# A change to a kernel

A Trainium2 kernel in raw Bass. Each change is traced through the code before it is run; then its result is given, and at the end why.

## The inputs

From the reference program:

~~~python
kernel_name = 'mk_flamingo_gated_d1_seqx_r4_9f9e9b'
~~~

The reference program's inputs, by name, type and shape:

~~~text
x: float32 [4, 1024, 256]
ctx_1024: float32 [4, 154, 256]
g_xattn: float32 [1]
g_ffn: float32 [1]
L0_xattn_Wq: float32 [256, 256]
L0_xattn_bq: float32 [256]
L0_xattn_Wk: float32 [256, 256]
L0_xattn_bk: float32 [256]
L0_xattn_Wv: float32 [256, 256]
L0_xattn_bv: float32 [256]
L0_xattn_Wo: float32 [256, 256]
L0_xattn_bo: float32 [256]
L0_ffn_W1: float32 [256, 1024]
L0_ffn_b1: float32 [1024]
L0_ffn_A1: float32 [3, 256, 8]
L0_ffn_B1: float32 [3, 8, 1024]
L0_ffn_R1: float32 [256, 3]
L0_ffn_W2: float32 [1024, 256]
L0_ffn_b2: float32 [256]
L0_ffn_A2: float32 [3, 1024, 8]
L0_ffn_B2: float32 [3, 8, 256]
L0_ffn_R2: float32 [1024, 3]
~~~

## The kernel

This version passes the check below. Parts that the changes do not touch are left out, as marked.

~~~python
from contextlib import ExitStack
import numpy as np
import concourse.bass as bass
from concourse import mybir
F32 = mybir.dt.float32
F32R = mybir.dt.float32r
ACT = mybir.ActivationFunctionType
ALU = mybir.AluOpType
AX = mybir.AxisListType
B, T, E, S, H = 4, 1024, 256, 154, 16
D = E // H
HID, NE, R = 1024, 3, 8
P = 128
CH = 512
UB = T // CH
TT = CH // P
FT = E // P
HT = HID // P
NG = H // 2
NQ = H // 4
SR = S - P
ZC = 28
# ... lines 23 to 30 stand in the diff
class Count:
    def __init__(self, sem, per):
        self.sem, self.per = sem, per
    def at(self, n, k=None):
        return self.per * n + (self.per if k is None else k)
def build(nc, x, ctx_in, wq, wkv, wo, w1, w2, a1, lora, tables, turns, out):
    with ExitStack() as stack:
        def sb(name, shape, dt=F32):
            return stack.enter_context(nc.sbuf_tensor(name, shape, dt))
        def count(name, per):
            return Count(stack.enter_context(nc.semaphore(name)), per)
# ... lines 42 to 49 left out
        heads_t = sb("heads_t", [P, NQ, 16, 32])
        o_t = heads_t[:, :, :, :].rearrange("p (f g) c r -> p f g (c r)", g=2)
        qT = sb("qT", [P, NG, CH], F32R)
        max_t = sb("max_t", [P, TT, 2, H // 2], F32R)
        max_f = split[0:H // 2, NQ * 512:].rearrange("p (f t) -> p f t", f=2)
        probs = sb("probs", [P, 8, CH])
# ... lines 56 to 60 left out
        h_hi = sb("h_hi", [P, HT, CH], F32R)
        h_lo = sb("h_lo", [P, HT, CH], F32R)
# ... lines 63 to 67 left out
        w2_hi, w2_lo = (sb(f"w2_{n}", [P, HT, W2N], F32R) for n in ("hi", "lo"))
        lora_sb = sb("lora_sb", [LR, HID + E], F32R)
        km = sb("km", [P, NG, 2, S], F32R)
        kr = sb("kr", [P, 2, 5 * P], F32R)
# ... lines 72 to 78 stand in the diff
        turn = sb("turn", [P, UB, 2, CH])
        ident_r = sb("ident_r", [P, P], F32R)
# ... lines 81 to 106 left out
        sin_k = cols(2 * D).rearrange("p (a r) -> p a r", a=2)
        bk_b, bv_b, bo_b = cols(E), cols(E), cols(E)
        g_b, mask, bq_c = cols(2), cols(2), cols(2)
        psX = stack.enter_context(nc.psum_tensor("psX", [P, 4, CH], F32))
        psF = stack.enter_context(nc.psum_tensor("psF", [P, 3, CH], F32))
        psO = stack.enter_context(nc.psum_tensor("psO", [P, CH], F32))
        def pv_bank(g):
            return psF[:, g // 2, :] if g % 2 else psO[:, :]
        def hidden_bank(d, m):
# ... lines 116 to 122 stand in the diff
            if d is LAST - 1 and k == 3:
                return psX[:, 2, :]
            return psF[:, F_OF_K[k], :]
# ... lines 126 to 135 left out
        const_v = count("const_v", 1)
# ... lines 137 to 143 left out
        xb_ready = count("xb_ready", 1)
        xT_ps, xT_lo_s = count("xT_ps", FT), count("xT_lo_s", FT)
# ... lines 146 to 152 stand in the diff
        maxT_s, max_rows = ([count(f"{n}{f}", per) for f in range(2)] for n, per in (("maxT_s", 1), ("max_rows", 32)))
        sc_ps, sc_exp = count("sc_ps", 10), count("sc_exp", 10)
        pv_ps, pv_t = count("pv_ps", NQ), count("pv_t", NQ)
        den_inv, o_norm = count("den_inv", 2), count("o_norm", 2)
        o_back, o_hi, o_lo = count("o_back", 2), count("o_hi", 2), count("o_lo", 2)
# ... lines 158 to 164 stand in the diff
        y_ps, y_out, stored = count("y_ps", TT), count("y_out", TT), count("stored", 16)
        ctxT_ps, ctxT_s = count("ctxT_ps", 1), count("ctxT_s", 1)
        k_ps, k_evac = count("k_ps", 1), count("k_evac", 2)
        v_ps, v_evac = count("v_ps", 1), count("v_evac", 5)
        k_rot, k_split = count("k_rot", 4), count("k_split", 2)
# ... lines 170 to 172 left out
        q6, q7 = probs[:, 6, :], probs[:, 7, :]
# ... lines 174 to 185 left out
        def low_args(n):
            hi, lo = halves[n]
# ... lines 188 to 196 stand in the diff
            sp.dma_start(x_ln[:, :, :], x_d[0, 0]).then_inc(x_loaded.sem, 16)
            def stage(n, src):
                sp.dma_start(staged[n], src).then_inc(w_loaded[n].sem, 16)
            stage("wq", wq)
            sp.dma_start(turn[:, 0], turns[0]).then_inc(turn_loaded.sem, 16)
            sp.dma_start(tab[:, :], tables).then_inc(tab_loaded.sem, 16)
            sp.dma_start(ctx_0[:, 0, :], ctx_in[0, 0:P]).then_inc(ctx_loaded.sem, 16)
            sp.dma_start(ctx_0[0:SR, 1, :], ctx_in[0, P:S]).then_inc(ctx_loaded.sem, 16)
            stage("w1", w1)
            sp.dma_start(wkv_sb[:, :, :], wkv.rearrange("(f p) n -> p f n", p=P)).then_inc(wkv_loaded.sem, 16)
            stage("wo", wo)
            sp.dma_start(a1_sb[:, :, :], a1.rearrange("p (f z) -> p f z", f=FT)).then_inc(a1_loaded.sem, 16)
            stage("lora1", lora[:, 0:HID])
            stage("lora2", lora[:, HID:HID + E])
# ... lines 211 to 223 stand in the diff
                    for hh in range(2):
                        sp.dma_start(qT[HR * hh + KM:HR * hh + KM + 1, 4 * f:4 * f + 4, :].bitcast(F32),
                                     max_f[4 * hh:4 * hh + 4, f, :].bitcast(F32)).then_inc(max_rows[f].sem, 16)
            sp.wait_ge(const_v.sem, 1)
            rows_of_queries(0)
            sp.wait_ge(w_lo["w1"].sem, 1)
            stage("w2a", w2[:, 0:n_w2])
            sp.wait_ge(w_lo["wq"].sem, 1)
            stage("w2b", w2[:, n_w2:n_w2 + W2N])
            sp.dma_start(turn[:, 1], turns[1]).then_inc(turn_loaded.sem, 16)
# ... lines 234 to 238 left out
        def _(pool):
# ... lines 240 to 249 left out
            def rstd(which, agg, eps_s, out_s, c):
                pool.wait_ge(agg.sem, agg.at(c))
                nc.gpsimd.tensor_tensor(ln_v[:, which, :], ln_m[:, which, :, 1], eps[:, :], ALU.add)
                nc.gpsimd.tensor_scalar(ln_n[:, which, :], ln_m[:, which, :, 0], -1.0, None,
                                        ALU.mult).then_inc(eps_s.sem, 1)
                pool.wait_ge(eps_s.sem, eps_s.at(c))
                nc.gpsimd.tensor_tensor(ln_r[:, which, :], ln_v[:, which, :], half[:, :],
                                        ALU.pow).then_inc(out_s.sem, 1)
# ... lines 258 to 263 stand in the diff
                    ins = nc.gpsimd.tensor_tensor(x1[:, u, k], x1[:, u, k], bo_b, ALU.add)
                ins.then_inc(xb_ready.sem, 1)
# ... lines 266 to 268 left out
            def step(b, u, first=False, last=False):
# ... lines 270 to 276 left out
                if not last:
                    rstd(0, ln1_agg, ln1_eps, ln1_rstd, c + 1)
# ... lines 279 to 284 stand in the diff
            pool.wait_ge(gbo_ready.sem, 1)
            step(0, 0, first=True)
# ... lines 287 to 291 left out
            step(B - 1, 1, last=True)
            rstd(1, ln2_agg, ln2_eps, ln2_rstd, 2 * B - 1)
        @block.scalar
        def _(act):
# ... lines 296 to 300 left out
            def heads_high(c, f2):
                act.wait_ge(o_back.sem, o_back.at(c, f2 + 1))
                copy(oT_hi[:, f2, :], o_t[:, f2, 1, :]).then_inc(o_hi.sem, 1)
            def store(b, u, e):
                act.wait_ge(y_out.sem, y_out.at(e))
                act.dma_start(out_d[b, u], x1[:, u]).then_inc(stored.sem, 16)
            def load(b, u, c):
                act.wait_ge(ln1_out.sem, ln1_out.at(c - 1))
                if u:
                    act.wait_ge(k_split.sem, k_split.at(b))
# ... lines 311 to 318 left out
            def load_ctx(b, c):
                act.wait_ge(ln1_out.sem, ln1_out.at(c + 1))
                act.dma_start(ctx_sb[:, 0, :], ctx_in[b, 0:P]).then_inc(ctx_loaded.sem, 16)
                act.dma_start(ctx_sb[0:SR, 1, :], ctx_in[b, P:S]).then_inc(ctx_loaded.sem, 16)
            def xT_high(c):
                act.wait_ge(xT_ps.sem, xT_ps.at(c, 1))
                copy(xT_hi[:, 0, :], psF[:, 1, :]).then_inc(xT_hi_a.sem, 1)
            def x2T_high(d, bank=2):
                for f in range(FT):
                    act.wait_ge(x2T_ps.sem, x2T_ps.at(d, f + 1))
                    copy(xT_hi[:, f, :], psX[:, bank + f, :]).then_inc(x2T_hi_s.sem, 1)
            def ctx_copy(b):
                act.wait_ge(ctxT_ps.sem, ctxT_ps.at(b))
                copy(ctxT[:, :, :], psF[:, CTX_BANK[b > 0], 0:2 * S].rearrange("p (f s) -> p f s", f=FT)).then_inc(ctxT_s.sem, 1)
            def normalise(which, src, c, rstd, done, free, tiles=range(TT)):
# ... lines 334 to 336 left out
                for k in tiles:
                    nc.scalar.activation(xn[:, k, :], src[:, k, :], ACT.Identity, bias=ln_b[:, which, k:k + 1],
                                         scale=ln_r[:, which, k:k + 1]).then_inc(done.sem, 1)
            def key_operands(b):
                act.wait_ge(km_ps.sem, km_ps.at(b, 2))
                for hh in range(2):
                    copy(km[:, 4:8, hh, 0:P], psX[:, 3, :].rearrange("p (g s) -> p g s", g=4),
                         scale=mask[:, hh:hh + 1]).then_inc(km_a.sem, 1)
# ... lines 345 to 348 left out
                copy(diagonal[0:HR, :, :, 0:SR], halves_r[0:HR]).then_inc(km_a.sem, 1)
                copy(diagonal[HR:P, :, 0:2, HR:HR + SR], halves_r[HR:P, :, 0:2]).then_inc(km_a.sem, 1)
                copy(kr[HR:P, :, 2 * P:2 * P + 320].rearrange("p r (c z) -> p r c z", z=P + 32)[:, :, :, 0:SR],
                     halves_r[HR:P, :, 2:4]).then_inc(km_a.sem, 1)
            def q_high(c, first):
                if not first:
                    act.wait_ge(pv_ps.sem, pv_ps.at(c - 1))
                for s in range(2):
                    act.wait_ge(q_rot.sem, q_rot.at(c, s + 1))
# ... lines 358 to 368 stand in the diff
            def gate2_exp(e, pr):
                act.wait_ge(g2_v.sem, g2_v.at(e, 8 * pr + 2))
# ... lines 371 to 381 left out
            def step(b, u, first=False, second=False, last=False):
                c = 2 * b + u
                d, e = c - 1, c - 2
# ... lines 385 to 395 stand in the diff
                    gate2_exp(e, 0)
                if full:
# ... lines 398 to 427 left out
                for i, (kind, n) in enumerate(SCORE_STEPS):
# ... lines 429 to 435 left out
                    nc.scalar.activation(dst, psX[:, 2 * (i % 2):2 * (i % 2) + 2, :], ACT.Exp).then_inc(sc_exp.sem, 1)
# ... lines 437 to 473 left out
            for pr in range(2):
                act.wait_ge(y_out.sem, y_out.at(d, 2 * pr + 2))
# ... lines 476 to 478 left out
        def _(dve):
# ... lines 480 to 492 left out
            def normalise2(d, u):
# ... lines 494 to 496 left out
                for k in (2, 3):
                    V.tensor_scalar(xn[:, k, :], x1[:, u, k, :], ln_m[:, 1, k, 0:1], ln_r[:, 1, k:k + 1],
                                    ALU.subtract, ALU.mult).then_inc(ln2_out_v.sem, 1)
            def gates_shift(v, n, i, K):
# ... lines 501 to 503 left out
                V.tensor_tensor(zsh[:, K], zc[:, K, NL:NL + NE],
                                zmax[:, K].unsqueeze(2).to_broadcast([P, nk, NE]), ALU.subtract).then_inc(v.sem, 1)
            def gates_weigh(v, e, n, i, K, e_done):
# ... lines 507 to 512 left out
                V.scalar_tensor_tensor(out=zw[:, K], in0=zex[:, K], scalar=1.0 / R,
                                       in1=zrec[:, K].unsqueeze(2).to_broadcast([P, nk, NE]),
                                       op0=ALU.mult, op1=ALU.mult).then_inc(v.sem, 1)
                dve.wait_ge(v.sem, v.at(n, i + 5))
                V.tensor_tensor(zg[:, K].rearrange("p k (e r) -> p (k e) r", r=R),
                                zc[:, K, 0:NL].rearrange("p k (e r) -> p k e r", r=R),
                                zw[:, K].unsqueeze(3).to_broadcast([P, nk, NE, R]),
                                ALU.mult).then_inc(v.sem, 1)
                dve.wait_ge(v.sem, v.at(n, i + 6))
                V.tensor_copy(zs[:, K].rearrange("p k (t r) -> p k t r", r=32)[:, :, 0::2, 0:NL],
                              zg[:, K].unsqueeze(2).to_broadcast([P, nk, 2, NL])).then_inc(v.sem, 1)
                dve.wait_ge(v.sem, v.at(n, i + 7))
                V.tensor_tensor(zs[:, K, 32:32 + NL], zg[:, K], zs[:, K, 0:NL].bitcast(F32),
                                ALU.subtract).then_inc(v.sem, 1)
            def residual(d, u):
                for j in range(2):
# ... lines 529 to 531 left out
                    V.scalar_tensor_tensor(out=x1[:, u, 2 * j:2 * j + 2, :],
                                           in0=psX[:, j, :].rearrange("p (k e) -> p k e", k=2),
                                           scalar=gate[:, 0:1], in1=x1[:, u, 2 * j:2 * j + 2, :],
                                           op0=ALU.mult, op1=ALU.add).then_inc(x1_s.sem, 1)
            def xT_split(c):
                dve.wait_ge(xT_ps.sem, xT_ps.at(c))
                V.tensor_copy(xT_hi[:, 1, :], psF[:, 2, :]).then_inc(xT_hi_v.sem, 1)
                for f, hi_s in enumerate((xT_hi_a, xT_hi_v)):
                    dve.wait_ge(hi_s.sem, hi_s.at(c))
                    V.tensor_tensor(xT_lo[:, f, :], psF[:, 1 + f, :], xT_hi[:, f, :].bitcast(F32),
                                    ALU.subtract).then_inc(xT_lo_s.sem, 1)
            def x2T_low(d, bank=2):
                for f in range(FT):
                    dve.wait_ge(x2T_hi_s.sem, x2T_hi_s.at(d, f + 1))
                    V.tensor_tensor(xT_lo[:, f, :], psX[:, bank + f, :], xT_hi[:, f, :].bitcast(F32),
                                    ALU.subtract).then_inc(x2T_lo_s.sem, 1)
            def q_products(c, u):
                dve.wait_ge(turn_loaded.sem, turn_loaded.at(u))
                for s in range(2):
                    dve.wait_ge(q_ps.sem, q_ps.at(c, s + 1))
                    for dst, w in ((q_c, s), (q_s, 1 - s)):
                        V.scalar_tensor_tensor(out=dst[:, w, :], in0=psX[:, s, :], scalar=bq_c[:, s:s + 1],
                                               in1=turn[:, u, w ^ s, :], op0=ALU.add, op1=ALU.mult).then_inc(q_prod.sem, 1)
            def q_turn(c):
# ... lines 556 to 563 stand in the diff
                dve.wait_ge(v_ps.sem, v_ps.at(b))
                V.tensor_tensor(v_sb[:, :, 0:D], psF[:, 2, 0:E].rearrange("p (h d) -> p h d", d=D),
                                bv_b.rearrange("p (h d) -> p h d", d=D), ALU.add).then_inc(v_evac.sem, 1)
                for j in range(4):
                    q = slice(32 * j, 32 * j + SR)
                    V.tensor_tensor(vr_sb[q, :, 32 * j:32 * j + D],
                                    psF[q, 2, E:2 * E].rearrange("p (g j d) -> p g j d", j=4, d=D)[:, :, j, :],
                                    bv_b[q, :].rearrange("p (g j d) -> p g j d", j=4, d=D)[:, :, j, :],
                                    ALU.add).then_inc(v_evac.sem, 1)
            def keys_bias(b):
                dve.wait_ge(k_ps.sem, k_ps.at(b))
                V.tensor_tensor(k_ev[:, 0, :], psF[:, 2, 0:E], bk_b, ALU.add).then_inc(k_evac.sem, 1)
                V.tensor_tensor(k_ev[0:SR, 1, :], psF[0:SR, 2, E:2 * E], bk_b[0:SR, :], ALU.add).then_inc(k_evac.sem, 1)
            def rotate_keys(b):
                dve.wait_ge(k_evac.sem, k_evac.at(b))
# ... lines 579 to 597 stand in the diff
                    V.tensor_scalar(km[:, 0:4, hh, 0:P], psX[:, 2, :].rearrange("p (g s) -> p g s", g=4),
                                    mask[:, hh:hh + 1], None, ALU.mult).then_inc(km_v.sem, 1)
                dve.wait_ge(km_a.sem, km_a.at(b))
                rest = psO[:, 0:NG * 32].rearrange("p (g s) -> p g s", g=NG)[:, :, 0:SR]
                for hh in range(2):
                    V.tensor_scalar(km[:, :, hh, P:S], rest, mask[:, hh:hh + 1], None, ALU.mult).then_inc(km_v.sem, 1)
            def h_low(d, m):
# ... lines 605 to 614 stand in the diff
            def copy_z2(d, k):
                n = (2, 3, 1, 4)[k] if d is LAST - 1 else (1, 2, 4, 3)[k] if d is LAST else k + 1
                dve.wait_ge(w2_ps.sem, w2_ps.at(d, n))
                z = psX[:, 2, 0:ZC] if d is LAST and k == 3 else out_bank(d, k)[:, E:W2N]
                V.tensor_copy(zc[:, k, 0:ZC], z).then_inc(g2_c.sem, 1)
            def gates2(d, pr):
                dve.wait_ge(g2_c.sem, g2_c.at(d, 3 if d is LAST - 1 and pr == 0 else 2 * pr + 2))
                K = slice(2 * pr, 2 * pr + 2)
                gates_shift(g2_v, d, 8 * pr, K)
                gates_weigh(g2_v, g2_e, d, 8 * pr, K, g2_e.at(d, pr + 1))
            def finish(d, u, k):
                dve.wait_ge(y_ps.sem, y_ps.at(d, k + 1))
                V.scalar_tensor_tensor(out=x1[:, u, k, :], in0=out_bank(d, k)[:, 0:E], scalar=gate[:, 1:2],
# ... lines 628 to 633 stand in the diff
                hv = heads_t[:, G2, :, :]
                packed = heads_t[:, 2 * f2, :, :].rearrange("p c (g d) -> p g c d", g=2)
# ... lines 636 to 638 left out
                V.tensor_tensor(packed, hv[:, :, :, 0:D], den[:, G2, :].unsqueeze(3).to_broadcast([P, 2, 16, D]),
                                ALU.mult).then_inc(o_norm.sem, 1)
# ... lines 641 to 643 left out
            def head_low(c, f2):
                dve.wait_ge(o_hi.sem, o_hi.at(c, f2 + 1))
                V.tensor_tensor(oT_lo[:, f2, :], o_t[:, f2, 1, :], oT_hi[:, f2, :].bitcast(F32),
                                ALU.subtract).then_inc(o_lo.sem, 1)
# ... lines 648 to 659 left out
            def step(b, u, first=False, second=False, last=False):
                c = 2 * b + u
                d, e = c - 1, c - 2
                full = not first and not second
                if first:
                    q_products(c, u)
                if first:
                    q_turn(c)
                    keys_bias(b)
# ... lines 669 to 682 stand in the diff
                elif u == 0:
                    values_bias(b)
# ... lines 685 to 710 left out
                if first:
                    for i in range(16):
                        reduce_max(c, i)
                        if i == 5:
                            ln1_stats(c + 1)
                else:
# ... lines 717 to 719 left out
                    gates1_weigh(d)
                    reduce_max(c, 0)
# ... lines 722 to 733 stand in the diff
                    xT_split(c + 1)
# ... lines 735 to 740 left out
                if u == 1 and not last:
# ... lines 742 to 749 stand in the diff
            V.memset(vr_sb[:, :, :], 0.0).then_inc(const_v.sem, 1)
            dve.wait_ge(const_p.sem, 5)
            V.tensor_copy(ident_r[:, :], ident_0).then_inc(const_v.sem, 1)
# ... lines 753 to 756 left out
            dve.wait_ge(const_v.sem, 6)
# ... lines 758 to 761 left out
            ins.then_inc(const_v.sem, 1)
            dve.wait_ge(gate_ready.sem, 1)
            V.tensor_scalar(bo_b, bo_b, gate[:, 0:1], None, ALU.mult).then_inc(gbo_ready.sem, 1)
# ... lines 765 to 806 left out
        def _(pe):
            mm = nc.tensor.matmul
            ident = ident_r[:, :].bitcast(F32)
            def tokens(k):
                return slice(P * k, P * k + P)
# ... lines 812 to 817 left out
            def transpose_x2(d, bank=2):
                for n, k in enumerate((0, 2, 1, 3)):
                    done = ln2_out_v if k >= 2 else ln2_out_a
                    pe.wait_ge(done.sem, done.at(d, k % 2 + 1))
# ... lines 822 to 835 left out
            def project_q(c, first):
                pe.wait_ge(xT_hi_a.sem, xT_hi_a.at(c))
                pe.wait_ge(xT_hi_v.sem, xT_hi_v.at(c))
                pe.wait_ge(xT_lo_s.sem, xT_lo_s.at(c))
                if first:
                    pe.wait_ge(w_lo["wq"].sem, 1)
                for s in range(2):
                    n = 0
                    for a, w in ((xT_hi, wq_hi), (xT_lo, wq_hi), (xT_hi, wq_lo)):
                        for f in range(FT):
                            ins = mm(psX[:, s, :], w[:, f, P * s:P * s + P], a[:, f, :], start=n == 0, stop=n == 5)
                            n += 1
                    ins.then_inc(q_ps.sem, 1)
            def project_out(d, c, second):
# ... lines 850 to 854 left out
                pe.wait_ge(o_lo.sem, o_lo.at(d))
# ... lines 856 to 879 left out
            def router1(d, second=False):
# ... lines 881 to 888 left out
                for a in (xT_hi, xT_lo):
                    for f in range(FT):
                        for k in range(TT):
                            z = psX[32 * k:32 * k + 32, 3, 0:P]
                            ins = mm(z, a1_sb[:, f, :], a[:, f, tokens(k)].bitcast(F32), start=n == 0, stop=n == 3)
                        n += 1
                ins.then_inc(z1_ps.sem, 1)
            def lora1_operand(d):
                pe.wait_ge(g1_v.sem, g1_v.at(d))
                o_ps = psO[0:LR, :].rearrange("r (j k p) -> r k j p", j=4, k=TT)
# ... lines 899 to 904 stand in the diff
                        pe.wait_ge(y_out.sem, y_out.at(d - 1, m - 1))
# ... lines 906 to 917 stand in the diff
                    mm(hidden_bank(d, m), w[:, f, P * m:P * m + P], a[:, f, :], start=n == 0, stop=False)
            def hidden_lora(d, m):
                if m == 0:
                    pe.wait_ge(z1T_s.sem, z1T_s.at(d))
                mm(hidden_bank(d, m), lora_sb[:, P * m:P * m + P], zT[:, :], start=False, stop=True).then_inc(w1_ps.sem, 1)
            def key_transposes(b):
                pe.wait_ge(k_split.sem, k_split.at(b))
                for g in range(NG):
                    ins = nc.tensor.transpose(psX[:, 2 + g // 4, tokens(g % 4)].bitcast(F32R), ks[:, 0, g, :], ident_r[:, :])
                    if g % 4 == 3:
                        ins.then_inc(km_ps.sem, 1)
                for g in range(NG):
# ... lines 930 to 958 stand in the diff
                if m1 == HT and not (k == 3 and d is LAST):
                    ins.then_inc(w2_ps.sem, 1)
            def last_routes():
                for m in range(HT):
                    for i, (a, w) in enumerate(((h_hi, w2_hi), (h_lo, w2_hi), (h_hi, w2_lo))):
                        ins = mm(psX[:, 2, 0:ZC], a[:, m, tokens(3)], w[:, m, E:W2N],
                                 start=m == 0 and i == 0, stop=m == HT - 1 and i == 2)
# ... lines 966 to 978 left out
            def max_transposed(c, half, first):
                pe.wait_ge(max_red.sem, max_red.at(c, 8 * half + 8))
# ... lines 981 to 987 left out
            def scores(c, i):
                if i < 2:
                    pe.wait_ge(max_red.sem, max_red.at(c, 15 + i))
                else:
                    pe.wait_ge(sc_exp.sem, sc_exp.at(c, i - 1))
                if i % 5 == 0:
                    pe.wait_ge(max_rows[i // 5].sem, max_rows[i // 5].at(c))
                kind, n = SCORE_STEPS[i]
# ... lines 996 to 1007 stand in the diff
            def values_rest(c, g, first, last):
                pe.wait_ge(sc_exp.sem, sc_exp.at(c, (1, 1, 6, 6)[g]))
                if g == 0:
                    pe.wait_ge(maxT_s[1].sem, maxT_s[1].at(c))
                    if first:
                        pe.wait_ge(const_v.sem, 7)
# ... lines 1014 to 1018 left out
            def values(c, part):
                pe.wait_ge(sc_exp.sem, sc_exp.at(c, (3, 5, 8, 10)[part]))
                for p in (2 * part, 2 * part + 1):
                    for hh in range(2):
                        g, j = 2 * (p // 4) + hh, (p + 2 * hh) % 4
                        ins = mm(pv_bank(g)[32 * j:32 * j + 32, :], v_sb[:, 4 * g + j, :], probs[:, 2 * (p % 4) + hh, :],
                                 start=False, stop=True)
                ins.then_inc(pv_ps.sem, 1)
            def step(b, u, first=False, second=False, last=False):
# ... lines 1028 to 1059 left out
                if first:
                    for i in range(16):
                        max_scores(c, i)
                        if i == 9:
                            max_transposed(c, 0, first)
                else:
                    transpose_x2(d)
                    if full:
                        out_tile(e, 3, HT - 2, HT)
# ... lines 1069 to 1106 stand in the diff
                scores(c, 3)
                values_rest(c, 1, first, last)
                scores(c, 4)
                values(c, 0)
                if u == 1 and not last:
# ... lines 1112 to 1116 left out
                if u == 1 and not last:
                    project_k(b + 1)
                if last:
                    out_tile(LAST - 1, 2, 3, 5)
                scores(c, 8)
                values_rest(c, 3, first, last)
                scores(c, 9)
                values_rest(c, 2, first, last)
# ... lines 1125 to 1133 stand in the diff
            step(0, 0, first=True)
            step(0, 1, second=True)
# ... lines 1136 to 1139 left out
            step(B - 1, 1, last=True)
            d, e = LAST, LAST - 1
# ... lines 1142 to 1168 left out
            out_tile(d, 2, 0, HT // 2)
            out_lora(d, 0)
            out_tile(d, 2, HT // 2, HT)
            out_tile(d, 3)
            lora2_operand(d, 1)
            out_lora(d, 1)
SCORE_STEPS = [("rest", 0), ("main", 0), ("main", 2), ("main", 4), ("main", 6),
# ... lines 1176 to 1181 stand in the diff
    f = np.float32
    base = (np.arange(0, D, 2, dtype=f) + f(0.4 * D)) / f(1.4 * D)
    inv = (f(1.0) / f(10000.0) ** (np.arange(D // 2, dtype=f) / f(D // 2))).astype(f)
    def cs(pos, down):
        pos = pos.astype(f)
        scale = (base[None, :] ** (pos[:, None] / f(E))).astype(f)
        if down:
            scale = (f(1.0) / scale).astype(f)
        ang = pos[:, None] * inv[None, :]
        c, s = np.cos(ang).astype(f) * scale, np.sin(ang).astype(f) * scale
        return np.concatenate([c, c], 1), np.concatenate([-s, s], 1)
    u, k, p = np.meshgrid(np.arange(UB), np.arange(TT), np.arange(P), indexing="ij")
    pos = (CH * u + TT * p + k).reshape(-1)
    dim = (np.arange(P) // NG) % (D // 2)
# ... lines 1196 to 1202 stand in the diff
def kernel(**inputs):
    import numpy as _np
    import concourse.bacc as _bacc
    from concourse.bass_utils import run_bass_kernel_spmd as _run
# ... lines 1207 to 1217 stand in the diff
        n = a.shape[1]
        return _np.concatenate([a.transpose(1, 0, 2).reshape(n, NL), r, _np.zeros((n, 1), r.dtype)], 1)
    a1 = lora_router(i["L0_ffn_A1"], i["L0_ffn_R1"])
    a1 = _np.concatenate([a1, _np.zeros((E, 32 - ZC), a1.dtype)], 1).reshape(FT, P, 32).transpose(1, 0, 2).reshape(P, -1)
    w2 = _np.concatenate([i["L0_ffn_W2"], lora_router(i["L0_ffn_A2"], i["L0_ffn_R2"])], 1)
    w2 = w2.reshape(HT, P, W2N).transpose(1, 0, 2).reshape(P, -1)
    lora = _np.zeros((LR, HID + E), _np.float32)
    lo = _np.concatenate([i["L0_ffn_B1"].reshape(NL, HID), i["L0_ffn_B2"].reshape(NL, E)], 1)
    bias = _np.concatenate([i["L0_ffn_b1"], i["L0_ffn_b2"]])
    for r in (0, 32, 64):
        lora[r:r + NL] = lo
    for r in (0, 64):
# ... lines 1230 to 1236 stand in the diff
              "lora": lora, "tables": tables, "turns": turns}
    arrays = {f"in_{n}_dram": _np.ascontiguousarray(a) for n, a in arrays.items()}
# ... lines 1239 to 1241 left out
    args.append(nc.dram_tensor("out_0_dram", (B, T, E), F32, kind="ExternalOutput").ap())
# ... lines 1243 to 1245 left out
~~~

## The check

Each version is built for the chip and then run in the instruction-level simulator with its race detector on. The run must end, and the outputs must be finite and agree with the reference within bounds. A version can fail by a data race, a semaphore race, a deadlock, NaN or inf, wrong values, a read of memory that it has not written, or a refusal by the build. The simulator fills memory that was never written with NaN and refuses most reads of bytes that still belong to an earlier tile.

## Change 1, to the kernel above

~~~diff
--- before.py
+++ after.py
@@ -23,8 +23,7 @@
 NL = NE * R
 W2N = E + ZC
 HR = 64
-KM = 3 * D
-KX = HR + KM
+KM = 6
 LR = 96
 EPS = 1e-5
 DSEL = 16
@@ -72,7 +71,7 @@
         v_sb = sb("v_sb", [P, H, 32])
         vr_sb = sb("vr_sb", [P, NQ, P])
         ks = sb("ks", [P, 2, NG, P], F32R)
-        zero = sb("zero", [NG, CH], F32R)
+        zero = sb("zero", [2 * NG, CH], F32R)
         ctx_sb, k_rc, k_ev, k_rs = x_ln[:, 0:2, :], x_ln[:, 0:2, :], x_ln[:, 2:4, :], xn[:, 0:2, :]
         ctxT = sb("ctxT", [P, FT, S])
         tab = sb("tab", [P, tables.shape[1]])
@@ -116,7 +115,7 @@
             if d is LAST:
                 return (psX[:, 0, :], psX[:, 1, :], psF[:, 0, :], psF[:, 1, :],
                         psF[:, 2, :], psX[:, 2, :], psX[:, 3, :], psX[:, 0, :])[m]
-            return psF[:, (m + 1) % 3, :]
+            return psX[:, 2, :] if m == 1 else psF[:, m % 3 if m else 1, :]
         def out_bank(d, k):
             if d is LAST:
                 return (psX[:, 1, :], psF[:, 0, :], psF[:, 1, :], psF[:, 2, :])[k]
@@ -146,7 +145,7 @@
         xT_hi_a, xT_hi_v = count("xT_hi_a", 1), count("xT_hi_v", 1)
         x2T_ps, x2T_hi_s, x2T_lo_s = count("x2T_ps", FT), count("x2T_hi_s", FT), count("x2T_lo_s", FT)
         q_ps, q_prod, q_rot = count("q_ps", 2), count("q_prod", 4), count("q_rot", 2)
-        q_hi, q_lo, q_rows = count("q_hi", 2), count("q_lo", 2), count("q_rows", 208)
+        q_hi, q_lo, q_rows = count("q_hi", 2), count("q_lo", 2), count("q_rows", 112)
         turn_loaded = count("turn_loaded", 16)
         max_ps, max_red = count("max_ps", TT * NG // 2), count("max_red", TT * NG // 2)
         maxT_ps = count("maxT_ps", 2)
@@ -158,7 +157,8 @@
         wo_ps, x1_s = count("wo_ps", 2), count("x1_s", 2)
         z1_ps, g1_v, g1_e = count("z1_ps", 1), count("g1_v", 9), count("g1_e", 1)
         z1T_ps, z1T_s = count("z1T_ps", 1), count("z1T_s", 1)
-        w1_ps, w1_hi_s, w1_lo_s = count("w1_ps", HT), count("h_hi_s", HT), count("h_lo_s", HT)
+        w1_ps, w1_hi_s = count("w1_ps", HT), count("h_hi_s", HT)
+        w1_lo_v, w1_lo_p, w1_f = (count(n, len(POOLED)) for n in ("h_lo_v", "h_lo_p", "h_f"))
         w2_ps = count("w2_ps", TT)
         g2_c, g2_v, g2_e = count("g2_c", TT), count("g2_v", 16), count("g2_e", 2)
         z2T_ps, z2T_s = count("z2T_ps", 2), count("z2T_s", 2)
@@ -188,9 +188,9 @@
             if n in ("lora1", "lora2"):
                 return dict(out=lo, in0=staged[n][64:LR, :], in1=hi[64:LR, :].bitcast(F32), op=ALU.subtract)
             return dict(out=lo, in0=staged[n], in1=hi.bitcast(F32), op=ALU.subtract)
-        def q_dst(hh, t, s):
-            r = HR * hh + D * t + D // 2 * s
-            return qT[r:r + D // 2, :, :].bitcast(F32)
+        def q_dst(t, s):
+            return qT[2 * t + s::8, :, :].bitcast(F32)
+        h_f = heads_t[:, :, :, :].rearrange("p a b c -> p a (b c)")
         block = stack.enter_context(nc.Block())
         @block.sync
         def _(sp):
@@ -211,13 +211,11 @@
             def rows_of_queries(c):
                 for s in range(2):
                     sp.wait_ge(q_hi.sem, q_hi.at(c, s + 1))
-                    for hh in range(2):
-                        sp.dma_start(q_dst(hh, 0, s), probs[64 * hh:64 * hh + 64, 4 + s, :]).then_inc(q_rows.sem, 16)
-                sp.dma_start(qT[KM:KM + 1, :, :].bitcast(F32), zero[:, :].bitcast(F32)).then_inc(q_rows.sem, 16)
+                    sp.dma_start(q_dst(0, s), probs[:, 4 + s, :]).then_inc(q_rows.sem, 16)
+                sp.dma_start(qT[KM::HR, :, :].bitcast(F32), zero[:, :].bitcast(F32)).then_inc(q_rows.sem, 16)
                 for s in range(2):
                     sp.wait_ge(q_lo.sem, q_lo.at(c, s + 1))
-                    for hh in range(2):
-                        sp.dma_start(q_dst(hh, 1, s), probs[64 * hh:64 * hh + 64, s, :]).then_inc(q_rows.sem, 16)
+                    sp.dma_start(q_dst(1, s), probs[:, s, :]).then_inc(q_rows.sem, 16)
             def rows_of_maxima(c):
                 for f in range(2):
                     sp.wait_ge(maxT_s[f].sem, maxT_s[f].at(c))
@@ -258,6 +256,11 @@
                 pool.wait_ge(out_s.sem, out_s.at(c, 1))
                 nc.gpsimd.tensor_tensor(ln_b[:, which, :], ln_n[:, which, :], ln_r[:, which, :],
                                         ALU.mult).then_inc(out_s.sem, 1)
+            def low_blocks(d):
+                for i, m in enumerate(POOLED):
+                    pool.wait_ge(w1_f.sem, w1_f.at(d, i + 1))
+                    nc.gpsimd.tensor_tensor(h_lo[:, m, :], h_f[:, i, :], h_hi[:, m, :].bitcast(F32),
+                                            ALU.subtract).then_inc(w1_lo_p.sem, 1)
             def residual_base(b, u):
                 pool.wait_ge(x1_loaded[u].sem, x1_loaded[u].at(b))
                 for k in range(TT):
@@ -279,6 +282,8 @@
                 if first:
                     stage_low("w2a")
                     stage_low("w2b")
+                else:
+                    low_blocks(c - 1)
                 residual_base(b, u)
             rstd(0, ln1_agg, ln1_eps, ln1_rstd, 0)
             stage_low("w1")
@@ -358,11 +363,15 @@
                     copy(qh[:, s, :], q_c[:, s, :]).then_inc(q_hi.sem, 1)
                 for s in range(2):
                     act.wait_ge(q_hi.sem, q_hi.at(c, s + 1))
-                    for hh in range(2):
-                        act.dma_start(q_dst(hh, 2, s), probs[64 * hh:64 * hh + 64, 4 + s, :]).then_inc(q_rows.sem, 16)
+                    act.dma_start(q_dst(2, s), probs[:, 4 + s, :]).then_inc(q_rows.sem, 16)
             def relu(d, m):
                 act.wait_ge(w1_ps.sem, w1_ps.at(d, m + 1))
                 nc.scalar.activation(h_hi[:, m, :], hidden_bank(d, m), ACT.Relu).then_inc(w1_hi_s.sem, 1)
+                if m in POOLED and d is not LAST:
+                    i = POOLED.index(m)
+                    if i == 0:
+                        act.wait_ge(o_lo.sem, o_lo.at(d))
+                    nc.scalar.activation(h_f[:, i, :], hidden_bank(d, m), ACT.Relu).then_inc(w1_f.sem, 1)
             def maxima_copy(c):
                 act.wait_ge(maxT_ps.sem, maxT_ps.at(c, 1))
                 copy(max_f[:, 0, :], psO[0:H // 2, :], scale=-1.0).then_inc(maxT_s[0].sem, 1)
@@ -385,11 +394,13 @@
                 full = not first and not second
                 if full and not last:
                     load(b + u, 1 - u, c + 1)
-                if not first:
+                if second:
                     heads_high(d, 1)
                 q_high(c, first)
                 if first:
                     load(0, 1, 1)
+                elif not second:
+                    heads_high(d, 1)
                 if u == 0:
                     key_operands(b)
                 if full:
@@ -556,8 +567,8 @@
                 dve.wait_ge(q_prod.sem, q_prod.at(c))
                 for s, op in enumerate((ALU.subtract, ALU.add)):
                     V.tensor_tensor(q_c[:, s, :], q_c[:, s, :], q_s[:, s, :], op).then_inc(q_rot.sem, 1)
-            def q_low(c):
-                for s in range(2):
+            def q_low(c, parts=range(2)):
+                for s in parts:
                     dve.wait_ge(q_hi.sem, q_hi.at(c, s + 1))
                     V.tensor_tensor(ql[:, s, :], q_c[:, s, :], qh[:, s, :].bitcast(F32), ALU.subtract).then_inc(q_lo.sem, 1)
             def values_bias(b):
@@ -579,19 +590,19 @@
                 V.tensor_tensor(k_rc.rearrange("p a (h r) -> p a h r", r=D), k_ev.rearrange("p a (h r) -> p a h r", r=D),
                                 cos_k.unsqueeze(2).to_broadcast([P, 2, H, D]), ALU.mult).then_inc(k_rot.sem, 1)
                 for a in range(2):
-                    V.tensor_tensor(k_rs[:, a, :].rearrange("p (h s r) -> p h s r", s=2, r=D // 2),
-                                    k_ev[:, a, :].rearrange("p (h s r) -> p h s r", s=2, r=D // 2)[:, :, ::-1, :],
-                                    sin_k[:, a, :].rearrange("p (s r) -> p s r", s=2).unsqueeze(1)
-                                    .to_broadcast([P, H, 2, D // 2]), ALU.mult).then_inc(k_rot.sem, 1)
+                    V.tensor_tensor(k_rs[:, a, :].rearrange("p (h r s) -> p h r s", s=2, r=D // 2),
+                                    k_ev[:, a, :].rearrange("p (h r s) -> p h r s", s=2, r=D // 2)[:, :, :, ::-1],
+                                    sin_k[:, a, :].rearrange("p (r s) -> p r s", s=2).unsqueeze(1)
+                                    .to_broadcast([P, H, D // 2, 2]), ALU.mult).then_inc(k_rot.sem, 1)
                 dve.wait_ge(k_rot.sem, k_rot.at(b, 3))
                 V.tensor_tensor(k_rc, k_rc, k_rs, ALU.add).then_inc(k_rot.sem, 1)
                 dve.wait_ge(k_rot.sem, k_rot.at(b, 4))
-                kf = k_rc.rearrange("p a (h r) -> p (a h) r", r=D)
-                kd = ks[:, :, :, :].rearrange("p a g (h r) -> p (a g h) r", h=2)
-                V.tensor_copy(kd[:, :, 0:2 * D].rearrange("p a (t r) -> p a t r", t=2),
-                              kf.unsqueeze(2).to_broadcast([P, 2 * H, 2, D])).then_inc(k_split.sem, 1)
+                kf = k_rc.rearrange("p a (q s) -> p (a q) s", s=2)
+                kd = ks[:, :, :, :].rearrange("p a g (r z) -> p (a g r) z", z=8)
+                V.tensor_copy(kd[:, :, 0:4].rearrange("p q (t s) -> p q t s", t=2),
+                              kf.unsqueeze(2).to_broadcast([P, H * D, 2, 2])).then_inc(k_split.sem, 1)
                 dve.wait_ge(k_split.sem, k_split.at(b, 1))
-                V.tensor_tensor(kd[:, :, 2 * D:KM], kf, kd[:, :, 0:D].bitcast(F32), ALU.subtract).then_inc(k_split.sem, 1)
+                V.tensor_tensor(kd[:, :, 4:6], kf, kd[:, :, 0:2].bitcast(F32), ALU.subtract).then_inc(k_split.sem, 1)
             def key_operands(b):
                 dve.wait_ge(km_ps.sem, km_ps.at(b, 1))
                 for hh in range(2):
@@ -605,10 +616,11 @@
                 dve.wait_ge(w1_hi_s.sem, w1_hi_s.at(d, m + 1))
                 V.scalar_tensor_tensor(out=h_lo[:, m, :], in0=hidden_bank(d, m), scalar=0.0,
                                        in1=h_hi[:, m, :].bitcast(F32), op0=ALU.max,
-                                       op1=ALU.subtract).then_inc(w1_lo_s.sem, 1)
-            def reduce_max(c, i):
+                                       op1=ALU.subtract).then_inc(w1_lo_v.sem, 1)
+            def reduce_max(c, n):
+                i = UNITS[n] if c else n
                 half, k, j = i // 8, i % 8 // 2, i % 2
-                dve.wait_ge(max_ps.sem, max_ps.at(c, i + 1))
+                dve.wait_ge(max_ps.sem, max_ps.at(c, n + 1))
                 V.tensor_reduce(max_t[:, k, half, :].rearrange("p (h g) -> p g h", h=2)[:, 2 * j:2 * j + 2, :],
                                 psX[:, 2 * j:2 * j + 2, 0:2 * S].rearrange("p g (h s) -> p g h s", h=2),
                                 AX.X, ALU.max).then_inc(max_red.sem, 1)
@@ -628,6 +640,8 @@
                                        in1=x1[:, u, k, :], op0=ALU.mult, op1=ALU.add).then_inc(y_out.sem, 1)
             def head_blocks(c, g):
                 dve.wait_ge(pv_ps.sem, pv_ps.at(c, 2 if g < 2 else 4))
+                if c:
+                    dve.wait_ge(w1_lo_p.sem, w1_lo_p.at(c - 1, g + 1))
                 V.transpose(heads_t[:, g, :, :].rearrange("p c r -> p (c r)"), pv_bank(g)).then_inc(pv_t.sem, 1)
             def head_norm(c, f2):
                 G2 = slice(2 * f2, 2 * f2 + 2)
@@ -669,14 +683,20 @@
                     q_low(c)
                     rotate_keys(b)
                 else:
+                    if not second:
+                        q_turn(c)
                     head_blocks(d, 2)
                     head_blocks(d, 3)
                     head_norm(d, 1)
                     head_back(d, 1)
-                    q_products(c, u)
-                    head_low(d, 1)
-                    q_turn(c)
-                    q_low(c)
+                    if second:
+                        q_turn(c)
+                        head_low(d, 1)
+                        q_low(c)
+                    else:
+                        q_low(c, (0,))
+                        head_low(d, 1)
+                        q_low(c, (1,))
                 if first:
                     key_operands(b)
                     values_bias(b)
@@ -722,12 +742,17 @@
                     if full:
                         finish(e, u, 3)
                     reduce_max(c, 1)
-                    for m in range(HT):
-                        if m < HT - 1:
-                            reduce_max(c, 2 * m + 2)
-                        h_low(d, m)
-                        if m < HT - 1:
-                            reduce_max(c, 2 * m + 3)
+                    h_low(d, 0)
+                    reduce_max(c, 2)
+                    h_low(d, 2)
+                    for n in range(3, 8):
+                        reduce_max(c, n)
+                    h_low(d, 4)
+                    for n in range(8, 12):
+                        reduce_max(c, n)
+                    h_low(d, 6)
+                    for n in range(12, 16):
+                        reduce_max(c, n)
                 dve.wait_ge(maxT_ps.sem, maxT_ps.at(c))
                 V.tensor_scalar(max_f[:, 1, :], psO[0:H // 2, :], -1.0, None, ALU.mult).then_inc(maxT_s[1].sem, 1)
                 if not last:
@@ -742,8 +767,10 @@
                     keys_bias(b + 1)
                     rotate_keys(b + 1)
                 head_low(c, 0)
+                if not last:
+                    q_products(c + 1, 1 - u)
             V.memset(zero[:, :].bitcast(F32), 0.0)
-            V.memset(qT[32:64, :, :].bitcast(F32), 0.0).then_inc(const_v.sem, 1)
+            V.memset(qT[:, :, :].bitcast(F32), 0.0).then_inc(const_v.sem, 1)
             V.memset(ks[:, :, :, :].bitcast(F32), 0.0).then_inc(const_v.sem, 1)
             V.memset(kr[:, :, :].bitcast(F32), 0.0).then_inc(const_v.sem, 1)
             V.memset(v_sb[:, :, :], 0.0).then_inc(const_v.sem, 1)
@@ -899,6 +926,12 @@
                 for k in range(TT):
                     ins = nc.tensor.transpose(o_ps[:, k].bitcast(F32R), zs[:, k, :], ident_r[:, :])
                 ins.then_inc(z1T_ps.sem, 1)
+            def block_taken(d, m):
+                done = w1_f if m in POOLED else w1_lo_v
+                pe.wait_ge(done.sem, done.at(d, m // 2 + 1))
+            def lows_done(d):
+                pe.wait_ge(w1_lo_v.sem, w1_lo_v.at(d))
+                pe.wait_ge(w1_lo_p.sem, w1_lo_p.at(d))
             def hidden_main(d, m, second=False, parts=(0, 1)):
                 if d is LAST:
                     if 2 <= m < 6:
@@ -906,12 +939,12 @@
                     elif m == 6:
                         pe.wait_ge(g1_v.sem, g1_v.at(d, 1))
                     elif m == 7:
-                        pe.wait_ge(w1_lo_s.sem, w1_lo_s.at(d, 1))
+                        pe.wait_ge(w1_lo_v.sem, w1_lo_v.at(d, 1))
                 elif parts[0] == 0:
-                    if m >= 3:
-                        pe.wait_ge(w1_lo_s.sem, w1_lo_s.at(d, m - 2))
-                    elif not second:
-                        pe.wait_ge(y_out.sem, y_out.at(d - 1, m + 2))
+                    if m >= 4:
+                        block_taken(d, m - 3 if m > 4 else 0)
+                    elif m != 1 and not second:
+                        pe.wait_ge(y_out.sem, y_out.at(d - 1, max(m + 1, 2)))
                 ops = [(a, w, f) for a, w in ((xT_hi, w1_hi), (xT_lo, w1_hi), (xT_hi, w1_lo)) for f in range(FT)]
                 for n in range(3 * parts[0], 3 * parts[-1] + 3):
                     a, w, f = ops[n]
@@ -930,29 +963,32 @@
                     ins = nc.tensor.transpose(psO[:, 32 * g:32 * g + SR].bitcast(F32R), ks[0:SR, 1, g, :],
                                               ident_r[0:SR, 0:SR])
                 ins.then_inc(km_ps.sem, 1)
-            def max_scores(c, i):
+            def max_scores(c, n):
+                i = UNITS[n] if c else n
                 half, k, j = i // 8, i % 8 // 2, i % 2
-                if i == 0:
+                before = [p for p in range(n) if (UNITS[p] if c else p) % 2 == j]
+                if n == 0:
                     pe.wait_ge(q_rows.sem, q_rows.at(c))
-                if i == 1 and c:
+                if before:
+                    pe.wait_ge(max_red.sem, max_red.at(c, before[-1] + 1))
+                elif j and c:
                     pe.wait_ge(g1_v.sem, g1_v.at(c - 1, 1))
-                if i >= 2:
-                    pe.wait_ge(max_red.sem, max_red.at(c, i - 1))
+                    block_taken(c - 1, 1)
                 for g in range(4 * half + 2 * j, 4 * half + 2 * j + 2):
-                    ins = mm(psX[:, g % 4, 0:2 * S].rearrange("p (h s) -> p h s", h=2), qT[0:KX, g, tokens(k)],
-                             km[0:KX, g, :, 0:S], start=True, stop=True)
+                    ins = mm(psX[:, g % 4, 0:2 * S].rearrange("p (h s) -> p h s", h=2), qT[:, g, tokens(k)],
+                             km[:, g, :, 0:S], start=True, stop=True)
                 ins.then_inc(max_ps.sem, 1)
             def out_tile(d, k, m0=0, m1=HT):
                 if k == 0 and d is not LAST:
                     pe.wait_ge(w1_hi_s.sem, w1_hi_s.at(d))
-                    pe.wait_ge(w1_lo_s.sem, w1_lo_s.at(d))
+                    lows_done(d)
                 if k == 3 and m0 == 0 and d is not LAST and d is not LAST - 1:
                     pe.wait_ge(y_out.sem, y_out.at(d, 1))
                 cs = slice(0, E if k == 3 and d is LAST else W2N)
                 for m in range(m0, m1):
                     if k == 0 and d is LAST:
                         pe.wait_ge(w1_hi_s.sem, w1_hi_s.at(d, m + 1))
-                        pe.wait_ge(w1_lo_s.sem, w1_lo_s.at(d, max(m + 1, 2)))
+                        pe.wait_ge(w1_lo_v.sem, w1_lo_v.at(d, max(m + 1, 2)))
                     for i, (a, w) in enumerate(((h_hi, w2_hi), (h_lo, w2_hi), (h_hi, w2_lo))):
                         ins = mm(out_bank(d, k)[:, cs], a[:, m, tokens(k)], w[:, m, cs],
                                  start=m == 0 and i == 0, stop=m == HT - 1 and i == 2)
@@ -996,12 +1032,12 @@
                 if kind == "rest":
                     for k in range(4):
                         for hh in range(2):
-                            rows = slice(HR * hh, HR * hh + KM + 1)
+                            rows = slice(HR * hh, HR * hh + HR)
                             ins = mm(psX[:, 2 * (i % 2) + hh, :], kr[rows, n // 2, P * k:P * k + P], qT[rows, 2 * n + k, :],
                                      start=k == 0, stop=k == 3)
                 else:
                     for hh in range(2):
-                        rows = slice(HR * hh, HR * hh + KM + 1)
+                        rows = slice(HR * hh, HR * hh + HR)
                         ins = mm(psX[:, 2 * (i % 2) + hh, :], km[rows, n // 2, hh, 0:P], qT[rows, n // 2, :],
                                  start=True, stop=True)
                 ins.then_inc(sc_ps.sem, 1)
@@ -1069,38 +1105,43 @@
                     pe.wait_ge(x1_s.sem, x1_s.at(d))
                     max_scores(c, 0)
                     router1(d, second)
-                    hidden_main(d, 0, second, (0,))
+                    hidden_main(d, 0, second)
+                    hidden_main(d, 1, second, (0,))
                     if full:
                         lora2_operand(e, 1)
-                    max_scores(c, 1)
+                    hidden_main(d, 1, second, (1,))
                     if full:
                         out_lora(e, 1)
-                    hidden_main(d, 0, second, (1,))
-                    hidden_main(d, 1, second)
+                    hidden_main(d, 2, second, (0,))
                     lora1_operand(d)
-                    for m in range(2, HT):
-                        max_scores(c, 2 * m - 2)
+                    hidden_main(d, 2, second, (1,))
+                    hidden_lora(d, 0)
+                    max_scores(c, 1)
+                    hidden_lora(d, 1)
+                    for m in range(3, HT):
                         hidden_main(d, m, second, (0,))
-                        if m == 2:
-                            hidden_lora(d, 0)
-                        max_scores(c, 2 * m - 1)
+                        hidden_lora(d, m - 1)
+                        for n in UNITS_AT[m][0]:
+                            max_scores(c, n)
                         if m == 5:
                             max_transposed(c, 0, False)
                         hidden_main(d, m, second, (1,))
-                        hidden_lora(d, m - 1)
+                        for n in UNITS_AT[m][1]:
+                            max_scores(c, n)
+                    hidden_lora(d, 7)
                     max_scores(c, 14)
-                    hidden_lora(d, 7)
                     max_scores(c, 15)
                 scores(c, 0)
                 max_transposed(c, 1, first)
                 scores(c, 1)
                 if last:
                     pe.wait_ge(w1_hi_s.sem, w1_hi_s.at(d))
-                    pe.wait_ge(w1_lo_s.sem, w1_lo_s.at(d))
+                    lows_done(d)
                     out_tile(LAST - 1, 2, 0, 3)
                 else:
                     if not first:
-                        pe.wait_ge(w1_lo_s.sem, w1_lo_s.at(d))
+                        block_taken(d, 6)
+                        block_taken(d, 7)
                     transpose_x(c + 1, psF[:, 1:3, :], ln1_out, xT_ps)
                 scores(c, 2)
                 values_rest(c, 0, first, last)
@@ -1125,9 +1166,9 @@
                 values(c, 2)
                 if last:
                     out_tile(LAST - 1, 2, 5, 8)
-                values(c, 3)
                 if not last:
                     project_q(c + 1, False)
+                values(c, 3)
             pe.wait_ge(const_v.sem, 6)
             transpose_x(0, psF[:, 1:3, :], ln1_out, xT_ps)
             ctx_transposed(0, ctx_0)
@@ -1176,6 +1217,9 @@
                ("rest", 2), ("main", 8), ("main", 10), ("main", 12), ("main", 14)]
 CTX_BANK = (0, 2)
 LAST = B * UB - 1
+UNITS_AT = {3: ((2, 3), (4,)), 4: ((5,), (6,)), 5: ((7, 8), (9,)), 6: ((10,), (11,)), 7: ((12,), (13,))}
+UNITS = [0, 2, 1, 4, 3, 6, 5, 7, 8, 9, 10, 11, 12, 13, 14, 15]
+POOLED = (1, 3, 5, 7)
 QT_ACT = [0, 1, 2, 3, 4, 6]
 F_OF_K = [0, 1, 2, 0]
 def position_tables():
@@ -1196,7 +1240,7 @@
     cq, sq = (t[:, D // 2:].reshape(UB, CH, D // 2)[:, :, dim].transpose(0, 2, 1) * f(D ** -0.5) for t in cs(pos, False))
     turns = np.stack([cq, sq], 2).astype(f)
     pos = (np.arange(P)[:, None] + P * np.arange(2)[None, :]).reshape(-1)
-    ck, sk = (t.reshape(P, -1) for t in cs(pos, True))
+    ck, sk = (t.reshape(P, 2, 2, D // 2).transpose(0, 1, 3, 2).reshape(P, -1) for t in cs(pos, True))
     head = np.arange(P) // HR
     mask = np.stack([(head == 0), (head == 1)], 1).astype(f)
     return np.concatenate([ck, sk], 1).astype(f), mask, turns
@@ -1207,11 +1251,10 @@
     i = {n: _np.asarray(a) for n, a in inputs.items()}
     dims = _np.arange(E).reshape(NG, 2, D // 2, 2)
     perm_q = dims.transpose(3, 1, 2, 0).reshape(-1)
-    perm = dims.transpose(0, 1, 3, 2).reshape(-1)
     order = [8 * (g // 2) + 2 * ((j + 2 * (g % 2)) % 4) + g % 2 for g in range(NQ) for j in range(4)]
     perm_v = _np.arange(E).reshape(H, D)[order].reshape(-1)
     wq = i["L0_xattn_Wq"].T[:, perm_q].reshape(FT, P, E).transpose(1, 0, 2).reshape(P, -1)
-    wkv = _np.concatenate([i["L0_xattn_Wk"].T[:, perm], i["L0_xattn_Wv"].T[:, perm_v]], 1)
+    wkv = _np.concatenate([i["L0_xattn_Wk"].T, i["L0_xattn_Wv"].T[:, perm_v]], 1)
     wo = i["L0_xattn_Wo"].T[perm_v].reshape(2, 2, 4, D, E).transpose(2, 1, 3, 0, 4).reshape(P, -1)
     w1 = i["L0_ffn_W1"].reshape(FT, P, HID).transpose(1, 0, 2).reshape(P, -1)
     def lora_router(a, r):
@@ -1230,7 +1273,7 @@
         lora[r + NL] = bias
     pos, mask, turns = position_tables()
     bq = i["L0_xattn_bq"][perm_q].reshape(2, P).T
-    rows = _np.concatenate([i["L0_xattn_bk"][perm], i["L0_xattn_bv"][perm_v], i["L0_xattn_bo"],
+    rows = _np.concatenate([i["L0_xattn_bk"], i["L0_xattn_bv"][perm_v], i["L0_xattn_bo"],
                             i["g_xattn"], i["g_ffn"]])
     tables = _np.concatenate([pos, _np.broadcast_to(rows, (P, rows.size)), mask, bq], 1)
     arrays = {"x": i["x"], "ctx": i["ctx_1024"], "wq": wq, "wkv": wkv, "wo": wo, "w1": w1, "w2": w2, "a1": a1,
~~~

### Trace

1. The diff, hunk by hunk.
- KM becomes 6 and KX goes. `zero` grows to 16 rows.
- `hidden_bank` puts m=1 in psX[2] and the others in psF[1],[2],[0],[1],[2],[0],[1].
- `q_rows` becomes 112. `w1_lo_s` splits into `w1_lo_v`, `w1_lo_p` and `w1_f`.
- `q_dst` steps partitions by 8. `h_f` is a view of `heads_t`.
- SP and ACT issue fewer query DMAs.
- Pool gains `low_blocks`, and ACT `relu` gains a second write into `h_f`.
- ACT moves `heads_high(d,1)` after `q_high` in full steps.
- DVE splits `q_low`, re-lays the keys, permutes `reduce_max`, makes `head_blocks` wait on `w1_lo_p`, keeps `h_low` for even m, and moves `q_products` to the previous step's end.
- PE gains `block_taken` and `lows_done`, new `max_scores` waits, full-height operands, a new interleave, and `project_q` ahead of `values(c, 3)`.
- Tables and weight permutations change.

2. Query rows. Does `q_dst(t, s)` match the source? `perm_q` orders partitions as (s, hh, r, g), so p = 64hh+8r+g. The destination `qT[2*t + s::8]` has 16 rows by 8 groups, so p lands in row 64hh+8r+2t+s, group g. Five SP and two ACT DMAs at 16 each give 112, which equals `count("q_rows", 112)`. `qT[KM::HR]` is rows 6 and 70, 2x8x512, against `zero` at 16x512. Sizes agree.

3. Key rows. Natural order within a head is 2r+s. `kd` has 2·8·16 = 256 groups of 8, and `kf` has 2·128 = 256 pairs. Columns 0:2 and 2:4 take the high part, 4:6 the low part. Against q high, low, high, the three products are right. `ck, sk` become (a, r, s), and `k_ev[..., ::-1]` swaps the pair. Rows 7, 15 and so on are finite because `V.memset(qT[:, :, :]...)` and the `ks` memset cover them. The line that writes the ones at KM is left out.

4. Hidden banks. Is each reuse guarded?
- m=0 (psF[1]) waits y_out 2, m=2 (psF[2]) waits 3, and m=3 (psF[0]) waits 4.
- m=4 waits h_low(0): `w1_lo_v` 1. m=5 waits h_low(2): 2.
- m=6 waits `block_taken(d,3)`: `w1_f` 2. m=7 waits `block_taken(d,4)`: `w1_lo_v` 3.
- m=1 in psX[2] follows `router1` on PE. That reads both xT parts, whose low halves are made from psX[2] and [3]; its waits are left out.
- The first odd unit, n=2 (i=1), waits `g1_v` and `block_taken(c-1,1)`, which is `w1_f` 1, the last reader of psX[2].

5. Maxima loop, c=1. Do PE and DVE wait in a circle?
- PE issues max 0, then `hidden_lora` 0, max 1 (max_red 1), `hidden_lora` 1 and 2, max 2, max 3 (red 2), and max 4 (red 3).
- DVE runs reduce 0, 1, h_low 0, reduce 2, h_low 2, reduce 3 to 7, and h_low 4. h_low 4 needs `hidden_lora(4)`, issued before max 7.
- Max 7 waits red 7, max 8 waits red 6. h_low 6 needs `hidden_lora(6)`, issued before max 12.
- The first eight entries of UNITS permute 0..7, so `max_transposed(c, 0)` at max_red 8 has a whole half. No cycle appears.

6. `h_f` lifetime. ACT's i=0 write waits `o_lo.at(d)`, after every read of head data for d. Pool waits `w1_f.at(d, i+1)`. `head_blocks(c, g)` waits `w1_lo_p.at(c-1, g+1)`, so slot g has been read before it is overwritten. Pool touches only SBUF, and `lows_done` covers PE's reads of `h_lo`. Pool handles d=0..6, including LAST-1 in the last step. ACT skips LAST, so the counts fit.

7. Moved `project_q(c + 1, False)`. What guards psX[0] and psX[1]? It writes `psX[:, s, :]` for s=0,1. Its waits, printed in full, are `xT_hi_a`, `xT_hi_v` and `xT_lo_s`, all at c+1.
- The earlier reader is `nc.scalar.activation(dst, psX[:, 2 * (i % 2):2 * (i % 2) + 2, :], ACT.Exp)`. For i=8 that is psX[0:2], and its completion is sc_exp 10c+9.
- PE order at the step's end is scores(8), values_rest(3), scores(9), values_rest(2), values(2), project_q, values(3).
- scores(9) waits sc_exp(c, 8), meaning i=0..7 are done. values_rest(2) waits 6. values(2) waits `(3, 5, 8, 10)[2]` = 8.
- Only values(3) waits 10, and it now comes after project_q. For c=0 PE has seen 8 and starts overwriting psX[0], while the exponential that needs 9 may still be reading it.

8. Could the xT waits supply that order? They would only if ACT's `xT_high(c+1)` came after exp i=8. On u=1 steps `project_k(b + 1)` reuses psF[2] (read by `keys_bias`) before scores(8) is issued. psF[2] holds xT's f=1 half, whose `xT_lo` subtraction follows the `hi_s` wait for f=0. So a sound passing version has `xT_high` done before exp 8. The guards in `project_k` and ACT's placement are left out, but this reading leaves the bank unordered. Same-engine order on PE does not hold back for ACT. The Trainium skill, "PSUM — Partial Sum Buffer", says a TensorE write and a ScalarE read in one bank and quadrant at once is a collision and must be semaphore-guarded.

9. Moved `q_products(c + 1, 1 - u)`. It waits `q_ps`, now incremented before values(c, 3). values(3) reads probs slots 4 to 7. `q6, q7 = probs[:, 6, :], probs[:, 7, :]` suggests query scratch in those slots, but the definitions of `q_c` and `q_s` are left out. The old place followed `head_blocks(d, 3)`, which waits pv_ps 4. If they alias, this is a second unordered pair; it stays open.

10. ACT order. `q_high(c)` before `heads_high(d, 1)` needs q_rot(c). DVE now issues `q_turn(c)` before its head blocks, and q_low(0) comes before head_low(d,1). No cycle there.

11. Weighing. Layout, counts, banks of the hidden blocks and the Pool path hold in the printed lines. The fault met first is in step 0: project_q's write to psX[0] and psX[1] has lost the sc_exp 10 wait that ordered it after exponential 8. The possible probs overlap is of the same kind. A data race is the forecast; the remaining doubt is ACT's unseen ordering.

Verdict before the run: it fails with a data race (chance of passing: 14 in 100).

### Result

The version failed with a data race.

~~~text
PsumBankConflict: PSUM bank conflict (core 0): PE WRITE(psX) and the earlier Activation READ(psX) both use PSUM bank 0, partitions 0-31, and nothing orders them: the earlier instruction is Activation instruction #40 and engine PE is only synchronized with Activation instructions through #39.
Prior Instruction I-506 : ACT Activation wait:S[pv_ps]>=2 out=[dt.float32@probs_set+2048:[[4096, 128], [1, 1024]]] in=[dt.float32@psX_set:[[2048, 128], [1, 1024]], 0, 1, 0] func=ActivationFunctionType.Exp  update:S[sc_exp]++1
Current Instruction I-3105 :  PE Matmult wait:S[xT_lo_s]>=4 out=[dt.float32@psX_set:[[2048, 128], [1, 512]]] in=[dt.float32r@xT_hi_set:[[1024, 128], [1, 512]], dt.float32r@wq_hi_set:[[512, 128], [1, 128]]] start_tensor_calc=True stop_tensor_calc=False tile_size=(128, 128) tile_position=(0, 0) 
~~~

## Trying a fix

Step 7: Activation #40, last of the exponentials, reads `psX` bank 0 unordered against I-3105, the first matmul of `project_q`, since PE knows Activation only through #39. It needs `sc_exp` 9. Step 9's likely overlap lost `pv_ps` 4 to the same swap; `q_products` takes that wait.

~~~diff
--- before.py
+++ after.py
@@ -559,4 +559,6 @@
             def q_products(c, u):
                 dve.wait_ge(turn_loaded.sem, turn_loaded.at(u))
+                if c:
+                    dve.wait_ge(pv_ps.sem, pv_ps.at(c - 1))
                 for s in range(2):
                     dve.wait_ge(q_ps.sem, q_ps.at(c, s + 1))
@@ -862,4 +864,6 @@
                 ins.then_inc(ctxT_ps.sem, 1)
             def project_q(c, first):
+                if c:
+                    pe.wait_ge(sc_exp.sem, sc_exp.at(c - 1, 9))
                 pe.wait_ge(xT_hi_a.sem, xT_hi_a.at(c))
                 pe.wait_ge(xT_hi_v.sem, xT_hi_v.at(c))
~~~

The ninth exponential is the last reader of `psX[:, 0:2]`, and it needs nothing from `project_q`, so the PE wait orders the bank without a circle. The DVE wait is the one `head_blocks` makes next anyway, and `values(c, 3)` needs no later DVE work. No count changes. What remains is a second fault in left-out lines: where `q_c` and `q_s` lie, and the guard on the hidden block in `psX[:, 2, :]`. A pass is more likely than not. Chance of passing: 77 in 100.

The patched version passed the check.

The pass confirms that ordering `project_q` after the ninth exponential clears the bank conflict, and the check met no second fault. #40 is i=8, not "last of the exponentials": the message has it read `psX` from offset 0, as an even i does, and write `probs` from 2048, slot 4, where `values` reads the result of ("main", 12). i=9 follows it. The `pv_ps` wait guesses at left-out `q_c` and `q_s`, was not tested alone, and may over-order. It is not simply the wait that `head_blocks` makes next: from c = 2 on, `q_turn(c)` stands between `q_products(c)` and `head_blocks`, so the wait holds `q_turn` too. Step 9's pair needs the `q_products` move too, not just the swap.

## Why change 1 failed

The Trainium skill's PSUM page gives the rule: a TensorE write and a ScalarE read of one bank and quadrant at once raise `PSUM_COLLISION` and mostly give wrong read data, so on a chip the kernel can give wrong results when the two overlap. Before the change, the wait for 10 inside `values(c, 3)` came first and protected banks 0 and 1. No chip run is shown.

The trace in hindsight. Step 7 decided it. The result settles step 8's doubt: no path through the `xT` waits orders the pair. Step 8 itself leaned on left-out lines and guessed at where `xT_high` stands in a sound version. Step 9's possible probs overlap rests on unseen definitions of `q_c` and `q_s`; the patched version adds a wait there, so its pass does not tell whether the overlap was real.

To carry over. When a block that touches a PSUM bank is moved ahead of another block on its engine, list the semaphore waits inside the block it overtakes and check whether one of them was all that ordered another engine's read or write of the same bank and quadrant.
